# Grouped-query attention with rotary embedding, similarity convolution and low-rank feed-forward

A Trainium2 kernel in raw Bass, and a series of changes to it. Each change is traced through the code, then its result is given.

The kernel handles 32 sequences of 128 rows by 1024 columns. In part 1, step `t` projects sequence `t` in 24 PE slots, runs scores and softmax chunks for `a = t - 1`, and weighs the values of `b = t - 2`; part 2 is a second pipelined loop for the output projection, convolution, normalisation and feed-forward. PE multiplies, DVE rotates, takes minima, inverts and transposes, Act squares, exponentiates and copies PSUM out, Pool adds and scales, and the sync queue carries the transfers, with queries and probabilities rearranged through DRAM scratch. The first and last four steps of part 1 are unrolled in Python and the middle runs in `Fori` with two steps per trip. Counting semaphores, most with targets from `after(t, per, k)`, are the ordering between queues, and each queue issues its own work in the printed order.

## The inputs

The reference program's inputs, by name, type and shape:

~~~text
x: float32 [32, 128, 1024]
ctx_4096: float32 [32, 128, 1024]
L0_attn_wq: float32 [1024, 1024]
L0_attn_wk: float32 [256, 1024]
L0_attn_wv: float32 [256, 1024]
L0_attn_wo: float32 [1024, 1024]
L0_xattn_weight: float32 [128, 128, 3]
L0_ffn_A: float32 [8, 16, 1024]
L0_ffn_B: float32 [8, 1024, 16]
L0_ffn_Wr: float32 [8, 1024]
L0_ffn_br: float32 [8]
~~~

## The kernel

This version passes the check below. Parts that the changes do not touch are left out, as marked.

~~~python
from contextlib import ExitStack
import numpy as np
import concourse.bass as bass
from concourse import mybir
F32 = mybir.dt.float32
F32R = mybir.dt.float32r
ALU = mybir.AluOpType
ACT = mybir.ActivationFunctionType
AX = mybir.AxisListType
B, S, D = 32, 128, 1024
P = 128
KT = D // P
HEADS, KVH, DH = 32, 8, 32
NU = 2
NI = KVH // NU
NJ = HEADS // KVH
NC = NU * NJ
HALF = DH // 2
BANK = 512
KV = KVH * DH
NG = 3
SLOTS = NG * KT
R, H = 16, 8
HR = H * R
LOWW = HR + H
FFN_SCALE = float(H) * 2.0
LN_EPS = 1e-5
COS_EPS = 1e-8
MASKED = 1e30
TAPS = 3
CB = D // P
SIM_PAD = 16
SIM_TABLE = (0, 0, 1, 2, 2)
SB = 32
QB = S // SB
RUNS = [(-(-S * m // TAPS), S * (m + 1) // TAPS) for m in range(TAPS)]
EDGES = [RUNS[m][1] for m in range(TAPS - 1)]
TB = (3, 2, 1, 0)
assert [SIM_TABLE[2 * e + k] for e in range(2) for k in range(TAPS)] == \
    [(TAPS * c + k) // S for c in EDGES for k in range(TAPS)]
def after(t, per, k):
    return t * per + k
def arrivals(t, par):
    return (t - par) * (16 // 2) + 16
def wait(eng, sem, count):
    if isinstance(count, int) and count <= 0:
        return
    eng.wait_ge(sem, count)
def valid(t):
    return not isinstance(t, int) or 0 <= t < B
def at_step(t, n):
    return isinstance(t, int) and t == n
def steps(eng, step, first, last, lead, tail):
    lo, hi = first + lead, last - tail + 1
    assert lo % 2 == 0 and hi % 2 == 0
    for t in range(first, lo):
        step(t, t % 2)
    with eng.Fori(lo // 2, hi // 2) as i:
        step(i * 2, 0)
        step(i * 2 + 1, 1)
    for t in range(hi, last + 1):
        step(t, t % 2)
# ... lines 63 to 69 left out
def build(nc, xT, x, ctx_in, wqkv, wo, wx, wa, wb, br, rope, mask, ident, out):
    ot_dram = nc.dram_tensor("ot_scratch", [B, P, D], F32, kind="Internal").ap()
    cs_dram = nc.dram_tensor("cs_scratch", [B, 2, D], F32, kind="Internal").ap()
    p_dram = nc.dram_tensor("p_scratch", [2, NU, P, QB, QB, NI, SB], F32, kind="Internal").ap()
    q_dram = nc.dram_tensor("q_scratch", [2, NU, P, NI, NJ, SB], F32, kind="Internal").ap()
    sim_dram = nc.dram_tensor("sim_scratch", [B, len(SIM_TABLE), D + SIM_PAD], F32, kind="Internal").ap()
    with ExitStack() as both:
        weights = both.enter_context(nc.sbuf_tensor("weights", [P, 2 * NG * KT * BANK], F32R))
        raw = both.enter_context(nc.sbuf_tensor("raw", [P, 2, D], F32))
        halves = both.enter_context(nc.sbuf_tensor("halves", [P, 2, 2, KT, S], F32R))
        wo_ps = [both.enter_context(nc.psum_tensor(f"wo_ps{n}", [P, BANK], F32)) for n in range(2)]
        xn0 = both.enter_context(nc.sbuf_tensor("xn0", [P, D], F32))
        handoff = (
            xn0, [both.enter_context(nc.semaphore(f"xn_in{n}")) for n in range(2)],
            [both.enter_context(nc.semaphore(f"o_in{n}")) for n in range(2)],
            both.enter_context(nc.semaphore("o_hi")),
            both.enter_context(nc.semaphore("o_lo")),
            both.enter_context(nc.semaphore("wo_done")),
            [both.enter_context(nc.semaphore(f"ot_out{n}")) for n in range(NU)],
            both.enter_context(nc.semaphore("ot_read")),
            both.enter_context(nc.semaphore("sim_made")),
            both.enter_context(nc.semaphore("sim_out")),
            (raw[:, 0, 0:D // 4], raw[:, 0, D // 4:BANK], raw[:, 0, BANK:D]))
        with ExitStack() as ctx:
            part1(nc, ctx, weights, raw, halves, wo_ps, handoff, xT, ctx_in, wqkv, wo, wx, wb,
                  rope, mask, ident, x, ot_dram, cs_dram, sim_dram, p_dram, q_dram)
        with ExitStack() as ctx:
            part2(nc, ctx, weights, raw, halves, wo_ps, handoff, x, wa, br, ident, ot_dram, sim_dram, out)
def part1(nc, ctx, weights, raw, halves, wo_ps, handoff, xT, ctx_in, wqkv, wo, wx, wb,
          rope, mask, ident, x, ot_dram, cs_dram, sim_dram, p_dram, q_dram):
    def sb(name, shape, dt=F32):
        return ctx.enter_context(nc.sbuf_tensor(name, shape, dt))
    def ps(name):
        return ctx.enter_context(nc.psum_tensor(name, [P, BANK], F32))
    def sem(name):
        return ctx.enter_context(nc.semaphore(name))
    w_sb = weights[:].rearrange("p (l g t n) -> p l g t n", l=2, g=NG, t=KT)
    xraw = raw[:].rearrange("p a (t s) -> p a t s", t=KT)
    xs = halves
    xn0, xn_in, o_in, o_hi, o_lo, wo_done, ot_out, ot_read, sim_made, sim_out, kept = handoff
    rope_t = sb("rope_t", [P, 2, 2, 1, DH])
    mask_t = sb("mask_t", [P, S])
# ... lines 112 to 127 left out
    blocks = sb("blocks", [P, NU, QB, QB, NI, SB])
    pt = sb("pt", [P, NU, NJ, QB, NI, SB])
    ot = sb("ot", [P, NU, BANK])
    ctx_t = sb("ctx_t", [P, (CB + 1) * S])
    sq = sb("sq", [P, D])
    nb = sb("nb", [P, D])
    csum = sb("csum", [P, 2, CB])
    qkv_ps = wo_ps
    s_ps = [ps(f"s_ps{i}") for i in range(NI)]
# ... lines 137 to 164 left out
    pv_done = sem("pv_done")
    sq_done = sem("sq_done")
    nb_done = sem("nb_done")
    summed = sem("summed")
    cs_out = sem("cs_out")
    held = sem("held")
    later_in = [sem(f"later_in{n}") for n in range(3)]
    later_hi = sem("later_hi")
    later_lo = [sem("later_lo_dve"), sem("later_lo_pool")]
    cs_in = sem("cs_in")
    cs_edge = sem("cs_edge")
    root = sem("root")
    cos_step = sem("cos_step")
    LAST = B + 1
    LEAD, TAIL = 4, 4
    PERIOD = SLOTS // NC
    AHEAD = 4
    BEHIND = 2
    SCORE_AT, FIRST_SCORE_AT, LAST_SCORE_AT = 8, 11, 5
    MOVES = 16 * QB
    SENT = 16 * 2
    STAGES = 4
    WK = 2
    GP = KT // WK
    PIECES = NG * GP
    HD = D // 2
    block = ctx.enter_context(nc.Block())
    def chunk(c):
        u, j = divmod(c, NC // NU)
        return u, TB[j], (TB[j] + 1) * SB
    def stage(n):
# ... lines 196 to 200 left out
    LATER = KT + 2
    BY_POOL = (1, 4, 8, 9)
    landing = [raw[:, 1], ctx_t[:, 0:D], sq[:]]
    def lands(n):
        return n % 3 if n < KT + 1 else 1
    def later_parts(n):
        src = landing[lands(n)]
# ... lines 208 to 215 left out
    QD = D // 4
# ... lines 217 to 219 left out
    def _(sp):
        def load_x(t, par):
            wait(sp, x_lo, after(t - 2, 2, 2))
            sp.dma_start(xraw[:, par], xT[t]).then_inc(x_in[par], 16)
        def load_ctx(t):
            wait(sp, sq_done, after(t - 1, 1, 1))
            wait(sp, nb_done, after(t - 1, 2, 2))
            first = ctx_in[t, 0, 0:1]
            sp.dma_start(ctx_t[:], bass.AP(tensor=first.tensor, offset=first.offset,
                                           ap=[[CB * S, P], [1, (CB + 1) * S]])).then_inc(c_in, 16)
        def move_v(t, par):
            wait(sp, pv_done, after(t - 2, NU, NU))
            wait(sp, rope_read, after(t, NG, 1))
            sp.dma_start(v_t[:, par], v_new[:]).then_inc(v_in, 16)
        def send_sums(t):
            wait(sp, sq_done, after(t, 1, 1))
            wait(sp, summed, after(t, 1, 1))
            sums = cs_dram[t, 0, 0:1]
            sp.dma_start(bass.AP(tensor=sums.tensor, offset=sums.offset, ap=[[CB, P], [D, 2], [1, CB]]),
                         csum[:]).then_inc(cs_out, 16)
        def send_q(t, par, u):
            wait(sp, q_turned, after(t, NU, u + 1))
            sp.dma_start(q_dram[par, u], qb[u].rearrange("p (i j q) -> p i j q", i=NI, j=NJ)).then_inc(q_out[u], 16)
        def fetch_q(t, par, u):
            wait(sp, scored, after(t - 1, NU, u + 1))
            wait(sp, q_out[u], after(t, 16, 16))
            for i in range(NI):
                dst = qt[i * DH:(i + 1) * DH, u].rearrange("p (b n) -> p b n", b=QB)
                src = q_dram[par, u, :, i].rearrange("(b d) j q -> d b (j q)", b=QB)
                sp.dma_start(dst, src).then_inc(qt_in[u], 16)
        def send_p(a, par, u, part):
            keys, rows = ((slice(0, QB), slice(2, QB)), (slice(0, 2), slice(0, 2)))[part]
            wait(sp, turned, after(a, NC, NJ * u + 2 * part + 2))
            sp.dma_start(p_dram[par, u, :, keys, rows], blocks[:, u, keys, rows]).then_inc(p_out[u], 16)
        def fetch_p(a, par, u):
            if at_step(a, 0):
                sp.wait_ge(set_up, 2)
            wait(sp, pv_done, after(a - 1, NU, u + 1))
            wait(sp, p_out[u], after(a, SENT, SENT))
            for kb in range(QB):
                src = p_dram[par, u, :, kb, kb:].rearrange("(j k) b i q -> k j b i q", j=NJ)
                sp.dma_start(pt[kb * SB:(kb + 1) * SB, u, :, kb:], src).then_inc(p_in[u], 16)
        def load_later(n):
            if n == 0:
                wait(sp, x_lo, 2 * B)
            elif n == 1:
                wait(sp, sq_done, B)
                wait(sp, nb_done, 2 * B)
            elif n == 2:
                wait(sp, sq_done, B)
            else:
                later_done(sp, max(m for m in range(n) if lands(m) == lands(n)))
            dst, arrived = landing[lands(n)], later_in[lands(n)]
            if n < KT:
                sp.dma_start(dst, wo[:, n, :]).then_inc(arrived, 16)
            elif n == KT + 1:
                sp.dma_start(dst, wb).then_inc(arrived, 16)
            else:
                sp.dma_start(dst[:, 0:TAPS * P], wx).then_inc(arrived, 16)
        def load_o(t):
            wait(sp, x_lo, 2 * (B - 1 + t))
            if t == 1:
                later_done(sp, KT - 2)
            for u in range(NU):
                wait(sp, ot_out[u], after(t, 16, 16))
            sp.dma_start(raw[:, t], ot_dram[t]).then_inc(o_in[t], 16)
        def load_sums():
            sums = cs_dram[0, 0, 0:1]
            sp.wait_ge(cs_out, 16 * B)
            sp.wait_ge(summed, B)
            for dst, at, width in ((sqs, 0, QD + 1), (nbs, D, QD)):
                sp.dma_start(dst, bass.AP(tensor=sums.tensor, offset=sums.offset + at,
                                          ap=[[2 * D, B], [QD, 4], [1, width]])).then_inc(cs_in, 16)
        def store_zeros():
            sp.wait_ge(set_up, 1)
            for row in range(2):
                sp.dma_start(sim_dram[:, row, 0:1], zero[0:B, :],
                             allow_slow_non_contiguous=True).then_inc(sim_out, 16)
# ... lines 298 to 301 left out
        for n in range(PIECES):
            wait(sp, w_lo, n - STAGES + 1)
            sp.dma_start(stage(n), wqkv[n // GP, :, (n % GP) * WK:(n % GP + 1) * WK, :]).then_inc(w_in[n % STAGES], 16)
            if n == GP + 1:
                sp.dma_start(rope_t[:], rope).then_inc(consts_in, 16)
                sp.dma_start(mask_t[:], mask).then_inc(consts_in, 16)
                sp.dma_start(id_t[:], ident).then_inc(consts_in, 16)
        load_x(1, 1)
        load_ctx(0)
        store_zeros()
        def step(t, par):
            a, b = t - 1, t - 2
            first, second = at_step(t, 0), at_step(t, 1)
            if first:
                load_x(2, 0)
                send_q(0, 0, 0)
                fetch_q(0, 0, 0)
                move_v(0, 0)
            if valid(b):
                send_p(b, par, 1, 1)
            if valid(a):
                send_q(a, 1 - par, 1)
            if valid(t + 1) and not second:
                load_ctx(t + 1)
            if at_step(t, B - 1):
                load_later(0)
                load_later(1)
                load_o(0)
            if at_step(t, B):
                load_sums()
                load_later(5)
                load_later(6)
            if valid(b):
                fetch_p(b, par, 1)
            if valid(a):
                fetch_q(a, 1 - par, 1)
            if second:
                send_sums(0)
            if valid(b):
                wait(sp, ot_read, after(b, NU, 1))
                sp.dma_start(ot_dram[b, :, 0:BANK], ot[:, 0]).then_inc(ot_out[0], 16)
            if at_step(t, LAST):
                store_own()
            if at_step(t, B):
                load_later(7)
                load_later(8)
                load_o(1)
                wait(sp, q_out[1], 16 * B)
                sp.dma_start(xn0[:], x[0]).then_inc(xn_in[0], 16)
            if at_step(t, B - 1):
                load_later(2)
            if valid(t + 2) and not first:
                load_x(t + 2, par)
            if valid(a):
                send_p(a, 1 - par, 0, 0)
            if valid(t) and not first and not second:
                send_sums(t)
            if valid(a):
                send_p(a, 1 - par, 0, 1)
            if at_step(t, B - 1):
                load_later(3)
            if at_step(t, B):
                load_later(9)
            if at_step(t, B - 1):
                load_later(4)
            if valid(t) and not first:
                send_q(t, par, 0)
            if valid(a):
                fetch_p(a, 1 - par, 0)
            if valid(t) and not first:
                fetch_q(t, par, 0)
            if valid(b) and not at_step(b, B - 1):
                wait(sp, ot_read, after(b, NU, 2))
                sp.dma_start(ot_dram[b, :, BANK:D], ot[:, 1]).then_inc(ot_out[1], 16)
            if valid(t) and not first:
                move_v(t, par)
            if second:
                load_ctx(2)
                send_sums(1)
            if valid(a):
                send_p(a, 1 - par, 1, 0)
        steps(sp, step, 0, LAST, LEAD, TAIL)
        sp.wait_ge(ot_out[0], 16 * B)
        sp.wait_ge(ot_out[1], 16 * (B - 1))
    @block.tensor
    def _(pe):
        def project(t, par, g, k):
            if g == 0 and k == 0:
                wait(pe, x_lo, after(t, 2, 2))
            if k == 0:
                wait(pe, rope_read, after(t, NG, g - 1))
            if isinstance(t, int) and t == 0 and k % WK == 0:
                pe.wait_ge(w_lo, g * GP + k // WK + 1)
            for n, (xl, wl) in enumerate(((0, 0), (0, 1), (1, 0))):
                mm = pe.matmul(qkv_ps[(par + g) % 2][:], xs[:, par, xl, k], w_sb[:, wl, g, k],
                               start=(k == 0 and n == 0), stop=(k == KT - 1 and n == 2))
            if k == KT - 1:
                mm.then_inc(qkv_done, 1)
        def turn_k(t, par):
            wait(pe, roped, after(t, NG, 1))
            wait(pe, kt_in, after(t - 1, 1, 1))
            for u in range(NU):
                mm = pe.transpose(turn_ps[:, u * P:(u + 1) * P], rot1[:, par, KV + u * P:KV + (u + 1) * P], id_t[:])
            mm.then_inc(k_turned, 1)
        def score(a, par, u):
            wait(pe, qt_in[u], after(a, 16 * NI, 16 * NI))
            wait(pe, kt_in, after(a, 1, 1))
            wait(pe, masked, after(a, NC, NJ * u))
            for c in range(u * NJ, (u + 1) * NJ):
                _, tb, w = chunk(c)
                for i in range(NI):
                    rows = slice(i * DH, (i + 1) * DH)
                    mm = pe.matmul(s_ps[i][:, tb * P:tb * P + w], qt[rows, u, tb * P:(tb + 1) * P],
                                   kt[rows, par, u * P:u * P + w], start=True, stop=True,
                                   tile_position=(i * DH, 0))
            mm.then_inc(scored, 1)
        def weigh(a, par, u):
            wait(pe, p_in[u], after(a, MOVES, MOVES))
            if u == 0:
                wait(pe, v_in, after(a, 16, 16))
            wait(pe, ot_read, after(a, NU, u))
            for i in range(NI):
                g = NI * u + i
                mm = pe.matmul(pv_ps[32 * i:32 * i + 32, :].rearrange("d (j b q) -> d j b q", j=NJ, b=QB),
                               v_t[:, par, g * DH:(g + 1) * DH],
                               pt[:, u, :, :, i], start=True, stop=True,
                               tile_position=(0, 32 * i))
            mm.then_inc(pv_done, 1)
# ... lines 430 to 440 left out
                mm.then_inc(wo_done, 1)
        def step(t, par):
            a, b = t - 1, t - 2
            if at_step(t, 0):
                for s in range(SLOTS):
                    if s == 2 * KT:
                        pe.wait_ge(consts_in, 48)
                        turn_k(0, 0)
                    project(0, 0, s // KT, s % KT)
                for k in range(AHEAD):
                    project(1, 1, 0, k)
                return
            burst = LAST_SCORE_AT if at_step(t, B) else FIRST_SCORE_AT if at_step(t, 1) else SCORE_AT
            for s in range(SLOTS):
                if valid(b):
                    if s % (NJ * PERIOD) == burst:
                        weigh(b, par, s // (NJ * PERIOD))
                if valid(a):
                    if s % (NJ * PERIOD) == burst:
                        score(a, 1 - par, s // (NJ * PERIOD))
                if valid(t):
                    if s == 20:
                        turn_k(t, par)
                    if not (at_step(t, 1) and s < AHEAD):
                        project(t, par, s // KT, s % KT)
                if at_step(t, B) and s % PERIOD > 0:
                    project_out(s % PERIOD - 1, s // PERIOD)
        steps(pe, step, 0, LAST, LEAD, TAIL)
    @block.vector
    def _(dve):
        def rotate(t, par, g):
            r = (par + g) % 2
            src, width = qkv_ps[r], KV if g == 0 else BANK
            tab = rope_t[:, 1 if g == 0 else 0]
            heads = width // DH
            wait(dve, qkv_done, after(t, NG, g + 1))
            wait(dve, roped, after(t, NG, g - 1))
            if g == 2:
                wait(dve, k_turned, after(t, 1, 1))
            q3 = src[:, 0:width].rearrange("p (h d) -> p h d", d=DH)
            o1 = rot1[:, r, 0:width].rearrange("p (h d) -> p h d", d=DH)
            o2 = rot2[:, r, 0:width].rearrange("p (h d) -> p h d", d=DH)
            cos = tab[:, 0, 0].unsqueeze(1).broadcast_to([P, heads, DH])
            dve.tensor_tensor(o1, q3, cos, ALU.mult)
            sin = tab[:, 1, 0].rearrange("p (z d) -> p z d", z=2).unsqueeze(1).broadcast_to([P, heads, 2, HALF])
            first = src[:, HALF:HALF + 1]
            swapped = bass.AP(tensor=first.tensor, offset=first.offset,
                              ap=[list(first.ap[0]), [DH, heads], [-HALF, 2], [1, HALF]])
            ins = dve.tensor_tensor(o2.rearrange("p h (z d) -> p h z d", z=2), swapped, sin, ALU.mult)
            if g == 0:
                wait(dve, v_in, after(t, 16, 0))
                ins = dve.tensor_copy(v_new[:], src[:, KV:2 * KV])
            ins.then_inc(rope_read, 1)
        def mask_min(a, c):
            u, tb, w = chunk(c)
            wait(dve, scored, after(a, NU, u + 1))
            wait(dve, expd, after(a, NC, c - 1))
            dve.sem_inc(held)
            for i in range(NI):
                ins = dve.tensor_tensor_reduce(sm[:, c % 2, i * P:i * P + w], s_ps[i][:, tb * P:tb * P + w],
                                               mask_t[:, P - w:P], 1.0, 3e38, ALU.add, ALU.min, smin[:, c % 2, i:i + 1])
            ins.then_inc(masked, 1)
        def invert(a, c):
            wait(dve, expd, after(a, NC, c + 1))
            wait(dve, scaled, after(a, NC, c - 1))
            dve.reciprocal(prec[:, c % 2], psum_row[:, c % 2]).then_inc(inverted, 1)
        def turn_q(t, u):
            wait(dve, roped, after(t, NG, 2 + u))
            wait(dve, q_out[u], after(t, 16, 0))
            dve.transpose(qb[u].rearrange("p (i j q) -> p i j q", i=NI, j=NJ), qn[u].rearrange("p (j i d) -> p i j d", j=NJ, i=NI)).then_inc(q_turned, 1)
        def turn_p(a, c):
            u, tb, w = chunk(c)
            wait(dve, scaled, after(a, NC, c + 1))
            if c % NJ == 0:
                wait(dve, p_out[u], after(a, SENT, 0))
            probs = pn[:, c % 2].rearrange("p (i b k) -> p b i k", i=NI, b=QB)
            dve.transpose(blocks[:, u, 0:tb + 1, tb], probs[:, 0:tb + 1]).then_inc(turned, 1)
# ... lines 518 to 522 left out
        def sum_neighbours(t):
            wait(dve, nb_done, after(t, 2, 2))
            wait(dve, cs_out, after(t, 16, 0))
            dve.tensor_reduce(csum[:, 1], nb[:].rearrange("p (j s) -> p j s", s=S), AX.X, ALU.add).then_inc(summed, 1)
        def invert_norms():
            dve.wait_ge(root, 1)
# ... lines 529 to 539 left out
        for n in range(PIECES):
            dve.wait_ge(w_hi, n + 1)
            dve.tensor_tensor(w_piece(n, 1), stage(n), w_piece(n, 0).bitcast(F32), ALU.subtract).then_inc(w_lo, 1)
            if n == 2 * GP - 1:
                dve.wait_ge(consts_in, 48)
                rotate(0, 0, 0)
            if n == PIECES - 2:
                rotate(0, 0, 1)
        def step(t, par):
            a, b = t - 1, t - 2
            if at_step(t, 0):
                dve.wait_ge(x_hi, 2)
                dve.tensor_tensor(xs[:, 1, 1], xraw[:, 1], xs[:, 1, 0].bitcast(F32), ALU.subtract).then_inc(x_lo, 2)
                turn_q(0, 0)
                return
            for p in range(NC):
                if p == 0 and valid(a):
                    rotate(a, 1 - par, 2)
                if p == 0 and valid(b):
                    invert(b, NC - 1)
                    turn_p(b, NC - 2)
                    turn_p(b, NC - 1)
                if p == 0 and valid(a):
                    turn_q(a, 1)
                if p == 0 and valid(t):
                    rotate(t, par, 0)
                if p == NJ and valid(a):
                    invert(a, NJ - 1)
                if p == NJ and valid(t):
                    rotate(t, par, 1)
                if p == NJ and valid(a):
                    turn_p(a, NJ - 2)
                    turn_p(a, NJ - 1)
                if p == NJ and valid(t):
                    turn_q(t, 0)
                if valid(a):
                    mask_min(a, p)
                if p % NJ > 0 and valid(a):
                    invert(a, p - 1)
                if at_step(t, 1) and p == 1:
                    sum_neighbours(0)
                if p == 3 and valid(t) and not at_step(t, 1) or at_step(t, 1) and p == 6:
                    sum_neighbours(t)
                if p % NJ >= BEHIND and valid(a):
                    turn_p(a, p - BEHIND)
                if at_step(t, B - 1) and p in (4, 7):
                    low_later((p - 4) // 3 * 2)
                if at_step(t, B) and p == 0:
                    low_later(3)
                if at_step(t, B) and p == 3:
                    dve.wait_ge(cs_in, 32)
                    edge = sqs[:, QD:QD + 1]
                    dve.tensor_scalar(edge, edge, 0.0, None, ALU.max).then_inc(cs_edge, 1)
                if at_step(t, B) and p in (3, 4, 5):
                    low_later(p + 2)
            if at_step(t, LAST):
                invert_norms()
                cosine(0)
                cosine(1)
        steps(dve, step, 0, LAST, LEAD, TAIL)
    @block.scalar
    def _(act):
        def high_x(t, par):
            wait(act, x_in[par], arrivals(t, par))
            wait(act, qkv_done, after(t - 2, NG, NG))
            nc.scalar.copy(xs[:, par, 0], xraw[:, par]).then_inc(x_hi, 1)
        def square(t):
            wait(act, c_in, after(t, 16, 16))
            wait(act, cs_out, after(t, 16, 0))
            for j in range(CB):
                cols = slice(j * S, (j + 1) * S)
                ins = nc.scalar.activation(sq[:, cols], ctx_t[:, cols], ACT.Square, accum_out=csum[:, 0, j:j + 1])
            ins.then_inc(sq_done, 1)
        def copy_k(t, par):
            wait(act, k_turned, after(t, 1, 1))
            wait(act, scored, after(t - 2, NU, NU))
            nc.scalar.copy(kt[:, par], turn_ps[:, 0:KV]).then_inc(kt_in, 1)
        def exponent(a, c):
            w = chunk(c)[2]
            wait(act, masked, after(a, NC, c + 1))
            wait(act, scaled, after(a, NC, c - 1))
            wait(act, inverted, after(a, NC, c - 1))
            for i in range(NI):
                ins = nc.scalar.activation(pexp[:, c % 2, i * P:i * P + w], sm[:, c % 2, i * P:i * P + w],
                                           ACT.Exp, bias=smin[:, c % 2, i:i + 1], scale=-1.0,
                                           accum_out=psum_row[:, c % 2, i:i + 1])
            ins.then_inc(expd, 1)
        def read_ot(a, u):
            wait(act, pv_done, after(a, NU, u + 1))
            if at_step(a, B - 1) and u == 1:
                act.wait_ge(o_lo, 2)
            else:
                wait(act, ot_out[u], after(a, 16, 0))
            nc.scalar.copy(ot_last if at_step(a, B - 1) and u == 1 else ot[:, u], pv_ps[:]).then_inc(ot_read, 1)
        def high_later(n):
            act.wait_ge(qkv_done, after(B - 1, NG, min(n // (KT // 2), 2) + 1))
# ... lines 636 to 648 left out
            nc.scalar.activation(norm, sqs, ACT.Sqrt).then_inc(root, 1)
        def high_out(t):
            act.wait_ge(o_in[t], 16)
            act.wait_ge(qkv_done, after(B - 2 + t, NG, NG))
            nc.scalar.copy(halves[:, t, 0].rearrange("p t s -> p (t s)"), raw[:, t]).then_inc(o_hi, 1)
        def step(t, par):
            a, b = t - 1, t - 2
            if at_step(t, 0):
                copy_k(0, 0)
                high_x(1, 1)
                square(0)
                return
            if valid(t) and not at_step(t, 1):
                square(t)
            for p in range(NC):
                if p == 2 and valid(t + 1):
                    high_x(t + 1, 1 - par)
                if p == 1 and valid(b):
                    read_ot(b, 0)
                if p == 5 and valid(b):
                    read_ot(b, 1)
                if p == 6 and valid(t):
                    copy_k(t, par)
                if valid(a):
                    exponent(a, p)
                if at_step(t, 1) and p == 3:
                    square(1)
                if at_step(t, B - 1):
                    if p == 2:
                        high_out(0)
                    if p in (3, 4):
                        high_later(p - 3)
                    if p in (6, 7):
                        high_later(p - 4)
                if at_step(t, B):
                    if p == 0:
                        high_later(4)
                    if p in (2, 3, 4, 5):
                        high_later(p + 3)
                    if p == 6:
                        high_out(1)
                    if p == 7:
                        high_later(9)
            if at_step(t, B):
                take_root()
        steps(act, step, 0, LAST, LEAD, TAIL)
    @block.gpsimd
    def _(pool):
        def low_x(t, par, half):
            k = slice(half * KT // 2, (half + 1) * KT // 2)
            wait(pool, x_hi, after(t, 1, 1))
            pool.tensor_tensor(xs[:, par, 1, k], xraw[:, par, k], xs[:, par, 0, k].bitcast(F32),
                               ALU.subtract).then_inc(x_lo, 1)
        def neighbour(t, half):
            lo, hi = half * HD, (half + 1) * HD
            wait(pool, c_in, after(t, 16, 16))
            wait(pool, summed, after(t - 1, 1, 1))
            pool.tensor_tensor(nb[:, lo:hi], ctx_t[:, lo:hi], ctx_t[:, lo + S:hi + S], ALU.mult).then_inc(nb_done, 1)
        def add_k(t, par):
            r = par % 2
            wait(pool, rope_read, after(t, NG, 1))
            wait(pool, k_turned, after(t - 1, 1, 1))
            pool.tensor_tensor(rot1[:, r, KV:2 * KV], rot1[:, r, 0:KV], rot2[:, r, 0:KV], ALU.add).then_inc(roped, 1)
        def add_q(t, par, u):
            r = (par + 1 + u) % 2
            wait(pool, rope_read, after(t, NG, 2 + u))
            wait(pool, q_turned, after(t - 1, NU, u + 1))
            pool.tensor_tensor(qn[u], rot1[:, r], rot2[:, r], ALU.add).then_inc(roped, 1)
        def scale(a, c):
            w = chunk(c)[2]
            wait(pool, inverted, after(a, NC, c + 1))
            wait(pool, turned, after(a, NC, c - 1))
            pool.tensor_tensor(pn[:, c % 2].rearrange("p (i s) -> p i s", i=NI)[:, :, 0:w],
                               pexp[:, c % 2].rearrange("p (i s) -> p i s", i=NI)[:, :, 0:w],
                               prec[:, c % 2].unsqueeze(2).broadcast_to([P, NI, w]), ALU.mult).then_inc(scaled, 1)
# ... lines 724 to 730 left out
                ins = pool.tensor_tensor(lo, src, hi.bitcast(F32), ALU.subtract)
            ins.then_inc(later_lo[1], 1)
        def low_out(t, half):
            cols = slice(half * HD, (half + 1) * HD)
            pool.wait_ge(o_hi, t + 1)
            hi, lo = (halves[:, t, part].rearrange("p t s -> p (t s)")[:, cols] for part in range(2))
            pool.tensor_tensor(lo, raw[:, t, cols], hi.bitcast(F32), ALU.subtract).then_inc(o_lo, 1)
        def step(t, par):
            a, b = t - 1, t - 2
            if at_step(t, 0):
                add_k(0, 0)
                add_q(0, 0, 0)
                return
            for p in range(NC):
                if p == 3 and valid(t):
                    add_k(t, par)
                if p == 0 and valid(a):
                    add_q(a, 1 - par, 1)
                if at_step(t, 1) and p == 0:
                    neighbour(0, 0)
                    neighbour(0, 1)
                if p == 0 and valid(b):
                    scale(b, NC - 1)
                if p > 0 and valid(a):
                    scale(a, p - 1)
                if p == 4 and valid(t):
                    add_q(t, par, 0)
                if p in (2, 3) and valid(t + 1):
                    low_x(t + 1, 1 - par, p - 2)
                if at_step(t, 1) and p == 4:
                    neighbour(1, 0)
                    neighbour(1, 1)
                if p in (5, 7) and valid(t + 1):
                    neighbour(t + 1, (p - 5) // 2)
                if at_step(t, B - 1):
                    if p in (3, 4):
                        low_out(0, p - 3)
                    if p == 6:
                        low_later(1)
                if at_step(t, B) and p in (2, 5):
                    low_later(4 * (p // 3 + 1))
            if at_step(t, LAST):
                low_out(1, 0)
                low_out(1, 1)
                low_later(9)
        steps(pool, step, 0, LAST, LEAD, TAIL)
def sim_row(sim_dram, n, shift):
    row = sim_dram[0, n, 0:1]
    return bass.AP(tensor=row.tensor, offset=row.offset + shift,
                   ap=[[len(SIM_TABLE) * (D + SIM_PAD), B], [D // 4, 4], [1, D // 4]])
def part2(nc, ctx, weights, raw, halves, wo_ps, handoff, x, wa, br, ident, ot_dram, sim_dram, out):
    def sb(name, shape, dt=F32):
        return ctx.enter_context(nc.sbuf_tensor(name, shape, dt))
    def ps(name):
        return ctx.enter_context(nc.psum_tensor(name, [P, BANK], F32))
    def sem(name):
        return ctx.enter_context(nc.semaphore(name))
    wo_sb, wb_sb, wx_sb = later_weights(weights)
    wx_sb = wx_sb.rearrange("p l (k o) -> p l k o", k=TAPS)
    PB = 3
    oraw, os_t = raw, halves
    xn0, xn_in, o_in, o_hi, o_lo, wo_done, ot_out, ot_read, sim_made, sim_out, kept = handoff
    _, right, ot_last = kept
    xn = (xn0, sb("xn1", [P, D]))
# ... lines 795 to 849 left out
    LAST = B + 2
    LEAD, TAIL = 6, 5
    UNITS = 2 * TAPS
    SLOTS2 = 2 * KT
    CONV_AT = (9, 11, 13, 15, 17, 20)
    FIRST_CONV_AT = (11, 13, 15, 17, 19, 20)
    LOWCHAIN = 2
    def ffn_place(t):
        return wo_ps if at_step(t, B - 2) else ffn_ps
    def conv_at(t):
        return FIRST_CONV_AT if at_step(t, 0) else CONV_AT
    block = ctx.enter_context(nc.Block())
    @block.sync
    def _(sp):
        def load_o(t, par):
            wait(sp, o_lo, after(t - 2, 2, 2))
            sp.dma_start(oraw[:, par], ot_dram[t]).then_inc(o_in[par], 16)
        def load_xn(t, par):
            wait(sp, added[0], after(t - 2, 2, 2))
            sp.dma_start(xn[par][:], x[t]).then_inc(xn_in[par], 16)
        def load_att(t, h):
            cols = slice(h * BANK, (h + 1) * BANK)
            wait(sp, prod_done, after(t - 1, UNITS, TAPS * (h + 1)))
            for (first, last), row in zip(RUNS, (0, 2, 3)):
                sp.dma_start(att[first:last, :, cols],
                             sim_dram[t, row, cols].unsqueeze(0).unsqueeze(0).broadcast_to([last - first, TAPS, BANK])
                             ).then_inc(att_in[h], 16)
            rows = sim_dram[t, 0:TAPS, cols]
            both_edges = bass.AP(tensor=rows.tensor, offset=rows.offset, ap=[[2 * (D + SIM_PAD), 2]] + [list(d) for d in rows.ap])
            sp.dma_start(att[EDGES[0]:EDGES[1] + 1:EDGES[1] - EDGES[0], :, cols], both_edges).then_inc(att_in[h], 16)
        sp.wait_ge(sim_made, 2)
# ... lines 881 to 885 left out
        def step(t, par):
            if at_step(t, 0):
                sp.wait_ge(ot_read, NU * B)
                sp.dma_start(ot_dram[B - 1, :, BANK:D], ot_last).then_inc(ot_out[1], 16)
                sp.wait_ge(sim_out, 16 * 7)
                load_att(0, 0)
                load_att(0, 1)
                for u in range(NU):
                    sp.wait_ge(ot_out[u], 16 * B)
            if valid(t + 2):
                load_o(t + 2, par)
            if valid(t + 1):
                load_xn(t + 1, 1 - par)
            if valid(t) and not at_step(t, 0):
                load_att(t, 0)
            if valid(t - 3):
                wait(sp, normed[2], after(t - 3, 1, 1))
                sp.dma_start(out[t - 3], res[:, 1 - par]).then_inc(stored[1 - par], 16)
            if valid(t) and not at_step(t, 0):
                load_att(t, 1)
# ... lines 906 to 910 left out
        def project(t, par, n, k):
            if n == 0 and k == 0:
                wait(pe, o_lo, after(t, 2, 2))
            if k == 0:
                wait(pe, added[0], after(t - 1, 2, n + 1))
            for m, (ol, wl) in enumerate(((0, 0), (0, 1), (1, 0))):
                mm = pe.matmul(wo_ps[n][:], os_t[:, par, ol, k], wo_sb[:, wl, k, n * BANK:(n + 1) * BANK],
                               start=(k == 0 and m == 0), stop=(k == KT - 1 and m == 2))
            if k == KT - 1:
                mm.then_inc(wo_done, 1)
# ... lines 921 to 958 left out
        def step(t, par):
            o, c, f, z = t, t - 1, t - 2, t - 3
            for s in range(SLOTS2):
                if valid(f) and s + SLOTS2 in conv_at(f):
                    convolve(f, conv_at(f).index(s + SLOTS2))
                if valid(c) and s in conv_at(c):
                    convolve(c, conv_at(c).index(s))
                if valid(z):
                    if s == 1:
                        turn_low(z)
                    if s == 3:
                        expand(z)
                if valid(f):
                    if s in (11, 12):
                        turn_x2(f, par, s - 11)
                    if s == 14:
                        reduce_rank(f)
                if valid(o) and not at_step(o, 0):
                    project(o, par, s // KT, s % KT)
# ... lines 978 to 1057 left out
        def step(t, par):
            c, f, z = t - 1, t - 2, t - 3
            if valid(c):
                add(c, 1 - par, 0, 1)
                count(c, 0, 1)
                average(c, 0)
            if valid(z):
                low_lt(z)
                add(z, 1 - par, 2, 0)
                add(z, 1 - par, 2, 1)
            if valid(c):
                multiply(c, 1 - par, 0)
            if valid(f):
                add(f, par, 1, 1)
                count(f, 1, 1)
                average(f, 1)
            if valid(c):
                multiply(c, 1 - par, 1)
            if valid(z):
                count(z, 2, 0)
                count(z, 2, 1)
                average(z, 2)
            if valid(c):
                multiply(c, 1 - par, 2)
            if valid(t):
                add(t, par, 0, 0)
                count(t, 0, 0)
            if valid(c):
                multiply(c, 1 - par, 3)
                multiply(c, 1 - par, 4)
                add(c, 1 - par, 1, 0)
                count(c, 1, 0)
            if valid(f):
                route(f)
            if valid(c):
                multiply(c, 1 - par, 5)
            if valid(f):
                gate_low(f)
# ... lines 1096 to 1161 left out
        def step(t, par):
            c, f, z = t - 1, t - 2, t - 3
            early = not at_step(t, 0) and not at_step(t, 1)
            if valid(t + 1) and early:
                high_o(t + 1, 1 - par)
            if valid(z):
                high_lt(z)
            if valid(c):
                normalise1(c, 1 - par)
                high_prod(c, 0)
                high_prod(c, 1)
            if valid(f):
                normalise2(f, par)
            if valid(c):
                high_prod(c, 2)
            if at_step(t, 1):
                high_o(2, 0)
            if valid(z):
                normalise3(z, 1 - par)
            if valid(f):
                copy_x2(f, 0)
            if valid(c):
                high_prod(c, 3)
            if valid(f):
                copy_x2(f, 1)
            if valid(c):
                high_prod(c, 4)
            if valid(f):
                gates(f)
            if valid(c):
                high_prod(c, 5)
# ... lines 1193 to 1228 left out
        def step(t, par):
            c, f, z = t - 1, t - 2, t - 3
            early = not at_step(t, 0) and not at_step(t, 1)
            if valid(c):
                invert_root(c, 0)
            if valid(t + 1) and early:
                low_o(t + 1, 1 - par, 0)
            if valid(c):
                low_prod(c, 0)
            if valid(f):
                invert_root(f, 1)
            if valid(c):
                low_prod(c, 1)
            if valid(z):
                invert_root(z, 2)
            if valid(c):
                low_prod(c, 2)
            if at_step(t, 1):
                low_o(2, 0, 0)
                low_o(2, 0, 1)
            if valid(t + 1) and early:
                low_o(t + 1, 1 - par, 1)
            if valid(c):
                for m in range(3, UNITS):
                    low_prod(c, m)
# ... lines 1254 to 1271 left out
def kernel(**inputs):
# ... lines 1273 to 1296 left out
    args = [nc.dram_tensor(k, v.shape, mybir.dt.from_np(v.dtype), kind="ExternalInput").ap()
            for k, v in arrays.items()]
    out = nc.dram_tensor("out", (B, S, D), F32, kind="ExternalOutput").ap()
# ... lines 1300 to 1303 left out
~~~

## The check

Each version is built for the chip and then run in the instruction-level simulator with its race detector on. The run must end, and the outputs must be finite and agree with the reference within bounds. A version can fail by a data race (a PSUM bank conflict among them), a semaphore race, a deadlock, NaN or inf, wrong values, a read of memory that it has not written, or a refusal by the build. The simulator fills memory that was never written with NaN and refuses most reads of bytes that still belong to an earlier tile.

## Change 1, to the kernel above

~~~diff
--- before.py
+++ after.py
@@ -231,12 +231,6 @@
             wait(sp, pv_done, after(t - 2, NU, NU))
             wait(sp, rope_read, after(t, NG, 1))
             sp.dma_start(v_t[:, par], v_new[:]).then_inc(v_in, 16)
-        def send_sums(t):
-            wait(sp, sq_done, after(t, 1, 1))
-            wait(sp, summed, after(t, 1, 1))
-            sums = cs_dram[t, 0, 0:1]
-            sp.dma_start(bass.AP(tensor=sums.tensor, offset=sums.offset, ap=[[CB, P], [D, 2], [1, CB]]),
-                         csum[:]).then_inc(cs_out, 16)
         def send_q(t, par, u):
             wait(sp, q_turned, after(t, NU, u + 1))
             sp.dma_start(q_dram[par, u], qb[u].rearrange("p (i j q) -> p i j q", i=NI, j=NJ)).then_inc(q_out[u], 16)
@@ -311,17 +305,15 @@
         store_zeros()
         def step(t, par):
             a, b = t - 1, t - 2
-            first, second = at_step(t, 0), at_step(t, 1)
-            if first:
+            if at_step(t, 0):
                 load_x(2, 0)
                 send_q(0, 0, 0)
                 fetch_q(0, 0, 0)
-                move_v(0, 0)
             if valid(b):
                 send_p(b, par, 1, 1)
             if valid(a):
                 send_q(a, 1 - par, 1)
-            if valid(t + 1) and not second:
+            if valid(t + 1):
                 load_ctx(t + 1)
             if at_step(t, B - 1):
                 load_later(0)
@@ -335,8 +327,6 @@
                 fetch_p(b, par, 1)
             if valid(a):
                 fetch_q(a, 1 - par, 1)
-            if second:
-                send_sums(0)
             if valid(b):
                 wait(sp, ot_read, after(b, NU, 1))
                 sp.dma_start(ot_dram[b, :, 0:BANK], ot[:, 0]).then_inc(ot_out[0], 16)
@@ -350,12 +340,16 @@
                 sp.dma_start(xn0[:], x[0]).then_inc(xn_in[0], 16)
             if at_step(t, B - 1):
                 load_later(2)
-            if valid(t + 2) and not first:
+            if valid(t + 2) and not at_step(t, 0):
                 load_x(t + 2, par)
             if valid(a):
                 send_p(a, 1 - par, 0, 0)
-            if valid(t) and not first and not second:
-                send_sums(t)
+            if valid(t):
+                wait(sp, sq_done, after(t, 1, 1))
+                wait(sp, summed, after(t, 1, 1))
+                sums = cs_dram[t, 0, 0:1]
+                sp.dma_start(bass.AP(tensor=sums.tensor, offset=sums.offset, ap=[[CB, P], [D, 2], [1, CB]]),
+                             csum[:]).then_inc(cs_out, 16)
             if valid(a):
                 send_p(a, 1 - par, 0, 1)
             if at_step(t, B - 1):
@@ -364,20 +358,17 @@
                 load_later(9)
             if at_step(t, B - 1):
                 load_later(4)
-            if valid(t) and not first:
+            if valid(t) and not at_step(t, 0):
                 send_q(t, par, 0)
             if valid(a):
                 fetch_p(a, 1 - par, 0)
-            if valid(t) and not first:
+            if valid(t) and not at_step(t, 0):
                 fetch_q(t, par, 0)
             if valid(b) and not at_step(b, B - 1):
                 wait(sp, ot_read, after(b, NU, 2))
                 sp.dma_start(ot_dram[b, :, BANK:D], ot[:, 1]).then_inc(ot_out[1], 16)
-            if valid(t) and not first:
+            if valid(t):
                 move_v(t, par)
-            if second:
-                load_ctx(2)
-                send_sums(1)
             if valid(a):
                 send_p(a, 1 - par, 1, 0)
         steps(sp, step, 0, LAST, LEAD, TAIL)
@@ -576,9 +567,9 @@
                     mask_min(a, p)
                 if p % NJ > 0 and valid(a):
                     invert(a, p - 1)
-                if at_step(t, 1) and p == 1:
+                if at_step(t, 1) and p == 0:
                     sum_neighbours(0)
-                if p == 3 and valid(t) and not at_step(t, 1) or at_step(t, 1) and p == 6:
+                if p == 3 and valid(t):
                     sum_neighbours(t)
                 if p % NJ >= BEHIND and valid(a):
                     turn_p(a, p - BEHIND)
@@ -658,7 +649,7 @@
                 high_x(1, 1)
                 square(0)
                 return
-            if valid(t) and not at_step(t, 1):
+            if valid(t):
                 square(t)
             for p in range(NC):
                 if p == 2 and valid(t + 1):
@@ -671,8 +662,6 @@
                     copy_k(t, par)
                 if valid(a):
                     exponent(a, p)
-                if at_step(t, 1) and p == 3:
-                    square(1)
                 if at_step(t, B - 1):
                     if p == 2:
                         high_out(0)
@@ -740,15 +729,14 @@
             if at_step(t, 0):
                 add_k(0, 0)
                 add_q(0, 0, 0)
+                neighbour(0, 0)
+                neighbour(0, 1)
                 return
             for p in range(NC):
                 if p == 3 and valid(t):
                     add_k(t, par)
                 if p == 0 and valid(a):
                     add_q(a, 1 - par, 1)
-                if at_step(t, 1) and p == 0:
-                    neighbour(0, 0)
-                    neighbour(0, 1)
                 if p == 0 and valid(b):
                     scale(b, NC - 1)
                 if p > 0 and valid(a):
@@ -757,7 +745,7 @@
                     add_q(t, par, 0)
                 if p in (2, 3) and valid(t + 1):
                     low_x(t + 1, 1 - par, p - 2)
-                if at_step(t, 1) and p == 4:
+                if at_step(t, 1) and p == 1:
                     neighbour(1, 0)
                     neighbour(1, 1)
                 if p in (5, 7) and valid(t + 1):
~~~

The change drops the special order for the first two steps: `send_sums` is inlined for every valid `t`, `move_v(0, 0)` follows the sums store, and `neighbour`, `square` and `sum_neighbours` run earlier. Two things are to be checked: whether `rotate(1, 1, 0)` gets its `v_in` count without `sum_neighbours(0)` having run, and whether `load_ctx(2)` gets `sq_done` and `nb_done` without `fetch_q(0, 1)` behind it.

`rotate(1, 1, 0)` executes `wait(dve, v_in, after(t, 16, 0))`, so it needs 16, and only `move_v(0, 0)` adds those 16. Sync's step 0 now issues `load_x(2, 0)`, `send_q(0, 0, 0)`, `fetch_q(0, 0, 0)`, `load_ctx(1)`, the sums store, then `move_v(0, 0)`. The store waits for `summed` 1, and the Trainium skill ("DMA: Bandwidth & Descriptors") puts such waits on the issuing sequencer, so `move_v` stays behind it. `summed` is raised by `sum_neighbours(0)`, which DVE's step 1 issues at `p == 0` after `rotate(t, par, 0)` and `mask_min(a, 0)`. The circle closes: DVE holds with `v_in` at 0 of 16, sync holds with `summed` at 0 of 1, and each stands in front of what the other needs.

`load_ctx(2)` needs `sq_done` 2 and `nb_done` 4. `square(1)` heads Act's step 1 and waits for `cs_out` 16 from that blocked store. `neighbour(1, 0)` follows `scale(0, 0)`, whose `inverted` 1 lies behind the held rotate. Neither needs the `u = 1` score; both are caught in the first circle.

Verdict: it deadlocks.

Result: the version deadlocked.

~~~text
DeadlockException: Deadlock detected!
simulate(): machine quiescent with 44 timeline(s) still parked — deadlock:
  core 0 I-1897: parked on SemWait { wait: SyncWait { sync_type: semaphore, id: 140, ant_name: Some("v_in"), wait_mode: sem_ge_imm, wait_value: Some(16), wait_reg: None }, receive_overhead_ns: 7 }
  core 0 I-1899: parked on DeviceAcquire { device: Engine { engine: DVE, component: WAIT_STAGE }, role: OTHER, parts: DeviceParts { mask: 65535, mode: 0 } }
  core 0 I-3021: parked on DeviceAcquire { device: Engine { engine: Activation, component: WAIT_STAGE }, role: OTHER, parts: DeviceParts { mask: 65535, mode: 0 } }
  core 0 I-3021: parked on SemWait { wait: SyncWait { sync_type: semaphore, id: 150, ant_name: Some("cs_out"), wait_mode: sem_ge_imm, wait_value: Some(16), wait_reg: None }, receive_overhead_ns: 8 }
[cut]
~~~

## Change 2, to the kernel above

~~~diff
--- before.py
+++ after.py
@@ -231,12 +231,6 @@
             wait(sp, pv_done, after(t - 2, NU, NU))
             wait(sp, rope_read, after(t, NG, 1))
             sp.dma_start(v_t[:, par], v_new[:]).then_inc(v_in, 16)
-        def send_sums(t):
-            wait(sp, sq_done, after(t, 1, 1))
-            wait(sp, summed, after(t, 1, 1))
-            sums = cs_dram[t, 0, 0:1]
-            sp.dma_start(bass.AP(tensor=sums.tensor, offset=sums.offset, ap=[[CB, P], [D, 2], [1, CB]]),
-                         csum[:]).then_inc(cs_out, 16)
         def send_q(t, par, u):
             wait(sp, q_turned, after(t, NU, u + 1))
             sp.dma_start(q_dram[par, u], qb[u].rearrange("p (i j q) -> p i j q", i=NI, j=NJ)).then_inc(q_out[u], 16)
@@ -311,8 +305,7 @@
         store_zeros()
         def step(t, par):
             a, b = t - 1, t - 2
-            first, second = at_step(t, 0), at_step(t, 1)
-            if first:
+            if at_step(t, 0):
                 load_x(2, 0)
                 send_q(0, 0, 0)
                 fetch_q(0, 0, 0)
@@ -321,7 +314,7 @@
                 send_p(b, par, 1, 1)
             if valid(a):
                 send_q(a, 1 - par, 1)
-            if valid(t + 1) and not second:
+            if valid(t + 1):
                 load_ctx(t + 1)
             if at_step(t, B - 1):
                 load_later(0)
@@ -335,8 +328,6 @@
                 fetch_p(b, par, 1)
             if valid(a):
                 fetch_q(a, 1 - par, 1)
-            if second:
-                send_sums(0)
             if valid(b):
                 wait(sp, ot_read, after(b, NU, 1))
                 sp.dma_start(ot_dram[b, :, 0:BANK], ot[:, 0]).then_inc(ot_out[0], 16)
@@ -350,12 +341,16 @@
                 sp.dma_start(xn0[:], x[0]).then_inc(xn_in[0], 16)
             if at_step(t, B - 1):
                 load_later(2)
-            if valid(t + 2) and not first:
+            if valid(t + 2) and not at_step(t, 0):
                 load_x(t + 2, par)
             if valid(a):
                 send_p(a, 1 - par, 0, 0)
-            if valid(t) and not first and not second:
-                send_sums(t)
+            if valid(t):
+                wait(sp, sq_done, after(t, 1, 1))
+                wait(sp, summed, after(t, 1, 1))
+                sums = cs_dram[t, 0, 0:1]
+                sp.dma_start(bass.AP(tensor=sums.tensor, offset=sums.offset, ap=[[CB, P], [D, 2], [1, CB]]),
+                             csum[:]).then_inc(cs_out, 16)
             if valid(a):
                 send_p(a, 1 - par, 0, 1)
             if at_step(t, B - 1):
@@ -364,20 +359,17 @@
                 load_later(9)
             if at_step(t, B - 1):
                 load_later(4)
-            if valid(t) and not first:
+            if valid(t) and not at_step(t, 0):
                 send_q(t, par, 0)
             if valid(a):
                 fetch_p(a, 1 - par, 0)
-            if valid(t) and not first:
+            if valid(t) and not at_step(t, 0):
                 fetch_q(t, par, 0)
             if valid(b) and not at_step(b, B - 1):
                 wait(sp, ot_read, after(b, NU, 2))
                 sp.dma_start(ot_dram[b, :, BANK:D], ot[:, 1]).then_inc(ot_out[1], 16)
-            if valid(t) and not first:
+            if valid(t) and not at_step(t, 0):
                 move_v(t, par)
-            if second:
-                load_ctx(2)
-                send_sums(1)
             if valid(a):
                 send_p(a, 1 - par, 1, 0)
         steps(sp, step, 0, LAST, LEAD, TAIL)
~~~

The change rewrites only the sync queue: the sums of `t` are stored at one place in every step, 0 and 1 included, and `load_ctx(2)` moves to the front of step 1. Two things are to be checked: whether `square(1)` and `neighbour(1, 1)` finish without the `fetch_q(0, 1)` queued behind `load_ctx(2)`, and whether `sum_neighbours(0)` runs without any transfer queued behind the sums store of step 0.

`load_ctx(2)` waits for `sq_done` 2 and `nb_done` 4. `square(1)` follows `exponent(0, 3)` and needs `c_in` 32 and `cs_out` 16, from `load_ctx(1)` and the sums store of step 0, both ahead. `neighbour(1, 1)` follows `scale(0, 3)` and `add_q(1, 1, 0)` at Pool's `p == 4`. Their `inverted` 4 and `rope_read` 5 come from `invert(a, NJ - 1)` and `rotate(t, par, 1)`, printed before `mask_min(a, p)` in DVE's `p == 4`. Chunks 0 to 3 have `u` 0 and ask for `scored` 1, raised at slot 11; `qkv_done` 5 comes at slot 15. The score that reads the `u = 1` fetch is at slot 23, so neither needs that fetch.

Before `sum_neighbours(0)` at `p == 1`, DVE needs `v_in` 16 from `move_v(0, 0)`, still in step 0's first block; `scored` 1, fed by `fetch_q(0, 0, 0)`; and `expd` 1 from `exponent(0, 0)`, which precedes `square(1)`. `nb_done` 2 comes from Pool's `p == 0`. Every transfer named is ahead of the store, so `summed` reaches 1 and releases it. The store of step 1 asks for `summed` 2, raised at DVE's `p == 6`; the last transfer needed up to there is `fetch_q(0, 0, 1)`, for `scored` 2, and it is ahead of that store too.

Verdict: it passes the check.

Result: the version passed the check.

## Change 3, on top of change 2

~~~diff
--- before.py
+++ after.py
@@ -180,7 +180,7 @@
     PERIOD = SLOTS // NC
     AHEAD = 4
     BEHIND = 2
-    SCORE_AT, FIRST_SCORE_AT, LAST_SCORE_AT = 8, 11, 5
+    SCORE_AT, LAST_SCORE_AT = 8, 5
     MOVES = 16 * QB
     SENT = 16 * 2
     STAGES = 4
@@ -309,7 +309,6 @@
                 load_x(2, 0)
                 send_q(0, 0, 0)
                 fetch_q(0, 0, 0)
-                move_v(0, 0)
             if valid(b):
                 send_p(b, par, 1, 1)
             if valid(a):
@@ -339,19 +338,19 @@
                 load_o(1)
                 wait(sp, q_out[1], 16 * B)
                 sp.dma_start(xn0[:], x[0]).then_inc(xn_in[0], 16)
+            if valid(t):
+                wait(sp, sq_done, after(t, 1, 1))
+                wait(sp, summed, after(t, 1, 1))
+                sums = cs_dram[t, 0, 0:1]
+                sp.dma_start(bass.AP(tensor=sums.tensor, offset=sums.offset, ap=[[CB, P], [D, 2], [1, CB]]),
+                             csum[:]).then_inc(cs_out, 16)
+                move_v(t, par)
             if at_step(t, B - 1):
                 load_later(2)
             if valid(t + 2) and not at_step(t, 0):
                 load_x(t + 2, par)
             if valid(a):
                 send_p(a, 1 - par, 0, 0)
-            if valid(t):
-                wait(sp, sq_done, after(t, 1, 1))
-                wait(sp, summed, after(t, 1, 1))
-                sums = cs_dram[t, 0, 0:1]
-                sp.dma_start(bass.AP(tensor=sums.tensor, offset=sums.offset, ap=[[CB, P], [D, 2], [1, CB]]),
-                             csum[:]).then_inc(cs_out, 16)
-            if valid(a):
                 send_p(a, 1 - par, 0, 1)
             if at_step(t, B - 1):
                 load_later(3)
@@ -368,8 +367,6 @@
             if valid(b) and not at_step(b, B - 1):
                 wait(sp, ot_read, after(b, NU, 2))
                 sp.dma_start(ot_dram[b, :, BANK:D], ot[:, 1]).then_inc(ot_out[1], 16)
-            if valid(t) and not at_step(t, 0):
-                move_v(t, par)
             if valid(a):
                 send_p(a, 1 - par, 1, 0)
         steps(sp, step, 0, LAST, LEAD, TAIL)
@@ -442,14 +439,14 @@
                 for k in range(AHEAD):
                     project(1, 1, 0, k)
                 return
-            burst = LAST_SCORE_AT if at_step(t, B) else FIRST_SCORE_AT if at_step(t, 1) else SCORE_AT
+            burst = LAST_SCORE_AT if at_step(t, B) else SCORE_AT
             for s in range(SLOTS):
+                if valid(a):
+                    if s % (NJ * PERIOD) == burst:
+                        score(a, 1 - par, s // (NJ * PERIOD))
                 if valid(b):
                     if s % (NJ * PERIOD) == burst:
                         weigh(b, par, s // (NJ * PERIOD))
-                if valid(a):
-                    if s % (NJ * PERIOD) == burst:
-                        score(a, 1 - par, s // (NJ * PERIOD))
                 if valid(t):
                     if s == 20:
                         turn_k(t, par)
@@ -553,8 +550,6 @@
                     turn_p(b, NC - 1)
                 if p == 0 and valid(a):
                     turn_q(a, 1)
-                if p == 0 and valid(t):
-                    rotate(t, par, 0)
                 if p == NJ and valid(a):
                     invert(a, NJ - 1)
                 if p == NJ and valid(t):
@@ -568,12 +563,14 @@
                     mask_min(a, p)
                 if p % NJ > 0 and valid(a):
                     invert(a, p - 1)
-                if at_step(t, 1) and p == 1:
+                if at_step(t, 1) and p == 0:
                     sum_neighbours(0)
-                if p == 3 and valid(t) and not at_step(t, 1) or at_step(t, 1) and p == 6:
+                if p == 3 and valid(t):
                     sum_neighbours(t)
                 if p % NJ >= BEHIND and valid(a):
                     turn_p(a, p - BEHIND)
+                if p == 2 and valid(t):
+                    rotate(t, par, 0)
                 if at_step(t, B - 1) and p in (4, 7):
                     low_later((p - 4) // 3 * 2)
                 if at_step(t, B) and p == 0:
@@ -650,7 +647,7 @@
                 high_x(1, 1)
                 square(0)
                 return
-            if valid(t) and not at_step(t, 1):
+            if valid(t):
                 square(t)
             for p in range(NC):
                 if p == 2 and valid(t + 1):
@@ -663,8 +660,6 @@
                     copy_k(t, par)
                 if valid(a):
                     exponent(a, p)
-                if at_step(t, 1) and p == 3:
-                    square(1)
                 if at_step(t, B - 1):
                     if p == 2:
                         high_out(0)
@@ -732,15 +727,14 @@
             if at_step(t, 0):
                 add_k(0, 0)
                 add_q(0, 0, 0)
+                neighbour(0, 0)
+                neighbour(0, 1)
                 return
             for p in range(NC):
                 if p == 3 and valid(t):
                     add_k(t, par)
                 if p == 0 and valid(a):
                     add_q(a, 1 - par, 1)
-                if at_step(t, 1) and p == 0:
-                    neighbour(0, 0)
-                    neighbour(0, 1)
                 if p == 0 and valid(b):
                     scale(b, NC - 1)
                 if p > 0 and valid(a):
@@ -749,7 +743,7 @@
                     add_q(t, par, 0)
                 if p in (2, 3) and valid(t + 1):
                     low_x(t + 1, 1 - par, p - 2)
-                if at_step(t, 1) and p == 4:
+                if at_step(t, 1) and p == 1:
                     neighbour(1, 0)
                     neighbour(1, 1)
                 if p in (5, 7) and valid(t + 1):
~~~

The change moves `move_v` up behind the sums store and `rotate(t, par, 0)` to `p == 2`, puts `score` before `weigh`, and drops step 1's special timing. Two things are to be checked: whether `move_v(t, par)` gets `summed` and `pv_done` without any transfer queued behind it, and whether `rotate(t, par, 0)` gets its `v_in` and raises `rope_read` without needing the PE work that waits for it.

The sums store ahead of `move_v(t, par)` asks for `summed` t + 1, raised at DVE's `p == 3`. Up to there DVE needs `scored` 2a + 1 from slot 8, whose `qt_in[0]` was fetched in step t - 1, and `p_out[0]` 32a, also sent then. `move_v` itself asks for `pv_done` 2b + 2, from `weigh(b, par, 1)` at slot 20. The score before it there reads `fetch_q(a, 1 - par, 1)` and needs `masked` 8a + 4 from `mask_min(a, 3)`; the weigh reads `fetch_p(b, par, 1)`. Both fetches are ahead in step t, so nothing behind `move_v` is needed.

`rotate(t, par, 0)` waits for `v_in` 16t from `move_v` of step t - 1. For t = 1 that follows the sums store of step 0, whose `sum_neighbours(0)` at `p == 0` precedes this rotate at `p == 2` and needs no `expd`. `qkv_done` 3t + 1 comes at slot 7. PE asks for `rope_read` 3t up to slot 15, given by `rotate(a, 1 - par, 2)` at `p == 0`, and for 3t + 1 only from slot 16. The rotate therefore needs nothing that waits for it.

Verdict: it passes the check.

Result: the version passed the check.

## Change 4, on top of change 2

~~~diff
--- before.py
+++ after.py
@@ -309,7 +309,6 @@
                 load_x(2, 0)
                 send_q(0, 0, 0)
                 fetch_q(0, 0, 0)
-                move_v(0, 0)
             if valid(b):
                 send_p(b, par, 1, 1)
             if valid(a):
@@ -368,7 +367,7 @@
             if valid(b) and not at_step(b, B - 1):
                 wait(sp, ot_read, after(b, NU, 2))
                 sp.dma_start(ot_dram[b, :, BANK:D], ot[:, 1]).then_inc(ot_out[1], 16)
-            if valid(t) and not at_step(t, 0):
+            if valid(t):
                 move_v(t, par)
             if valid(a):
                 send_p(a, 1 - par, 1, 0)
@@ -568,9 +567,9 @@
                     mask_min(a, p)
                 if p % NJ > 0 and valid(a):
                     invert(a, p - 1)
-                if at_step(t, 1) and p == 1:
+                if at_step(t, 1) and p == 0:
                     sum_neighbours(0)
-                if p == 3 and valid(t) and not at_step(t, 1) or at_step(t, 1) and p == 6:
+                if p == 3 and valid(t):
                     sum_neighbours(t)
                 if p % NJ >= BEHIND and valid(a):
                     turn_p(a, p - BEHIND)
@@ -650,7 +649,7 @@
                 high_x(1, 1)
                 square(0)
                 return
-            if valid(t) and not at_step(t, 1):
+            if valid(t):
                 square(t)
             for p in range(NC):
                 if p == 2 and valid(t + 1):
@@ -663,8 +662,6 @@
                     copy_k(t, par)
                 if valid(a):
                     exponent(a, p)
-                if at_step(t, 1) and p == 3:
-                    square(1)
                 if at_step(t, B - 1):
                     if p == 2:
                         high_out(0)
@@ -732,6 +729,8 @@
             if at_step(t, 0):
                 add_k(0, 0)
                 add_q(0, 0, 0)
+                neighbour(0, 0)
+                neighbour(0, 1)
                 return
             for p in range(NC):
                 if p == 3 and valid(t):
~~~

The change puts `move_v(0, 0)` at its usual place late in step 0, runs `square(1)` and `sum_neighbours(1)` at their usual places, moves `sum_neighbours(0)` to `p == 0` of step 1, and adds `neighbour(0, ...)` calls to Pool's step 0. Two things are to be checked: whether `rotate(1, 1, 0)` gets its `v_in` count without `sum_neighbours(0)` having run, and whether `nb_done` rises exactly twice per `t`, with no `neighbour` reading `ctx_t` after its reload is released.

Sync's step 0 now issues `move_v(0, 0)` behind the sums store, which waits for `summed` 1. DVE's step 1 has `rotate(t, par, 0)`, waiting for `v_in` 16, before `sum_neighbours(0)`. Each stands behind the other, a circle. That is a second fault: a deadlock shows only once every queue has stopped, and Pool gets further first.

Pool's step 0 now issues both `neighbour(0, ...)` calls, and the lines under `if at_step(t, 1) and p == 0:` issue them again, so `nb_done` rises four times for t = 0. The repeat follows `add_q(a, 1 - par, 1)`, whose `rope_read` 3 comes from a rotate ahead of the stuck one. Its own waits are `c_in` 16, already met, and `summed` 0, which `wait` skips. Nothing it waits for follows the first call's completion, so two unordered writes meet on `nb[:, 0:512]`: a data race.

By the Trainium skill ("GPSIMD Engine Reference") each core finishes its share before starting the next instruction, so this overwrite alone would not harm a chip. The count would: `load_ctx(1)` is released at `nb_done` 2, and the repeat may read the reloaded `ctx_t`.

Verdict: it fails with a data race.

Result: the version failed with a data race.

~~~text
RaceCondition: Single-core race (core 0)
WRITE(nb) without proper synchronization with prior op WRITE(nb) which is Pool instruction #12, but this WRITE is only synchronized with Pool instructions through #11.
Prior Instruction I-3764 :  PL TensorTensor wait:S[c_in]>=16 out=[dt.float32@nb_set:[[1024, 128], [1, 512]]] in=[dt.float32@ctx_t_set:[[1152, 128], [1, 512]], dt.float32@ctx_t_set+128:[[1152, 128], [1, 512]]] op=AluOpType.mult  update:S[nb_done]++1
Current Instruction I-3770 :  PL TensorTensor wait:S[c_in]>=16 out=[dt.float32@nb_set:[[1024, 128], [1, 512]]] in=[dt.float32@ctx_t_set:[[1152, 128], [1, 512]], dt.float32@ctx_t_set+128:[[1152, 128], [1, 512]]] op=AluOpType.mult  update:S[nb_done]++1
~~~

## Change 5, on top of change 3

~~~diff
--- before.py
+++ after.py
@@ -180,7 +180,7 @@
     PERIOD = SLOTS // NC
     AHEAD = 4
     BEHIND = 2
-    SCORE_AT, LAST_SCORE_AT = 8, 5
+    SCORE_AT = 5
     MOVES = 16 * QB
     SENT = 16 * 2
     STAGES = 4
@@ -309,25 +309,24 @@
                 load_x(2, 0)
                 send_q(0, 0, 0)
                 fetch_q(0, 0, 0)
-            if valid(b):
-                send_p(b, par, 1, 1)
-            if valid(a):
-                send_q(a, 1 - par, 1)
             if valid(t + 1):
                 load_ctx(t + 1)
             if at_step(t, B - 1):
                 load_later(0)
                 load_later(1)
                 load_o(0)
+            if valid(a):
+                send_q(a, 1 - par, 1)
             if at_step(t, B):
                 load_sums()
                 load_later(5)
                 load_later(6)
             if valid(b):
-                fetch_p(b, par, 1)
+                send_p(b, par, 1, 1)
             if valid(a):
                 fetch_q(a, 1 - par, 1)
             if valid(b):
+                fetch_p(b, par, 1)
                 wait(sp, ot_read, after(b, NU, 1))
                 sp.dma_start(ot_dram[b, :, 0:BANK], ot[:, 0]).then_inc(ot_out[0], 16)
             if at_step(t, LAST):
@@ -356,6 +355,9 @@
                 load_later(3)
             if at_step(t, B):
                 load_later(9)
+            if valid(b) and not at_step(b, B - 1):
+                wait(sp, ot_read, after(b, NU, 2))
+                sp.dma_start(ot_dram[b, :, BANK:D], ot[:, 1]).then_inc(ot_out[1], 16)
             if at_step(t, B - 1):
                 load_later(4)
             if valid(t) and not at_step(t, 0):
@@ -364,9 +366,6 @@
                 fetch_p(a, 1 - par, 0)
             if valid(t) and not at_step(t, 0):
                 fetch_q(t, par, 0)
-            if valid(b) and not at_step(b, B - 1):
-                wait(sp, ot_read, after(b, NU, 2))
-                sp.dma_start(ot_dram[b, :, BANK:D], ot[:, 1]).then_inc(ot_out[1], 16)
             if valid(a):
                 send_p(a, 1 - par, 1, 0)
         steps(sp, step, 0, LAST, LEAD, TAIL)
@@ -439,16 +438,17 @@
                 for k in range(AHEAD):
                     project(1, 1, 0, k)
                 return
-            burst = LAST_SCORE_AT if at_step(t, B) else SCORE_AT
             for s in range(SLOTS):
                 if valid(a):
-                    if s % (NJ * PERIOD) == burst:
+                    if s % (NJ * PERIOD) == SCORE_AT:
                         score(a, 1 - par, s // (NJ * PERIOD))
                 if valid(b):
-                    if s % (NJ * PERIOD) == burst:
-                        weigh(b, par, s // (NJ * PERIOD))
+                    if s == 9:
+                        weigh(b, par, 0)
+                    if s == 17:
+                        weigh(b, par, 1)
                 if valid(t):
-                    if s == 20:
+                    if s == 14:
                         turn_k(t, par)
                     if not (at_step(t, 1) and s < AHEAD):
                         project(t, par, s // KT, s % KT)
@@ -547,27 +547,23 @@
                 if p == 0 and valid(b):
                     invert(b, NC - 1)
                     turn_p(b, NC - 2)
-                    turn_p(b, NC - 1)
                 if p == 0 and valid(a):
                     turn_q(a, 1)
-                if p == NJ and valid(a):
-                    invert(a, NJ - 1)
-                if p == NJ and valid(t):
+                if p == 0 and valid(b):
+                    turn_p(b, NC - 1)
+                if p == 4 and valid(t):
                     rotate(t, par, 1)
-                if p == NJ and valid(a):
-                    turn_p(a, NJ - 2)
-                    turn_p(a, NJ - 1)
-                if p == NJ and valid(t):
-                    turn_q(t, 0)
                 if valid(a):
                     mask_min(a, p)
-                if p % NJ > 0 and valid(a):
+                if p == 5 and valid(t):
+                    turn_q(t, 0)
+                if p > 0 and valid(a):
                     invert(a, p - 1)
                 if at_step(t, 1) and p == 0:
                     sum_neighbours(0)
                 if p == 3 and valid(t):
                     sum_neighbours(t)
-                if p % NJ >= BEHIND and valid(a):
+                if p >= BEHIND and valid(a):
                     turn_p(a, p - BEHIND)
                 if p == 2 and valid(t):
                     rotate(t, par, 0)
@@ -652,9 +648,9 @@
             for p in range(NC):
                 if p == 2 and valid(t + 1):
                     high_x(t + 1, 1 - par)
-                if p == 1 and valid(b):
+                if p == 3 and valid(b):
                     read_ot(b, 0)
-                if p == 5 and valid(b):
+                if p == 6 and valid(b):
                     read_ot(b, 1)
                 if p == 6 and valid(t):
                     copy_k(t, par)
@@ -733,14 +729,14 @@
             for p in range(NC):
                 if p == 3 and valid(t):
                     add_k(t, par)
+                if p == 4 and valid(t):
+                    add_q(t, par, 0)
                 if p == 0 and valid(a):
                     add_q(a, 1 - par, 1)
                 if p == 0 and valid(b):
                     scale(b, NC - 1)
                 if p > 0 and valid(a):
                     scale(a, p - 1)
-                if p == 4 and valid(t):
-                    add_q(t, par, 0)
                 if p in (2, 3) and valid(t + 1):
                     low_x(t + 1, 1 - par, p - 2)
                 if at_step(t, 1) and p == 1:
~~~

The change issues `score` at slots 5 and 17, `weigh` at 9 and 17 and `turn_k` at 14, and reorders sync transfers, `invert`, `turn_p`, `turn_q`, `add_q` and `read_ot` to match. Two things are to be checked: whether all that PE awaits before `score(a, 1 - par, 1)` comes without `mask_min(a, 4)`, and whether `read_ot(b, 0)` at `p == 3` needs no transfer queued behind the `ot[:, 0]` store.

PE's score at slot 17 needs `masked` 8a + 4, from `mask_min(a, 3)`. Before it, slots 5 and 9 read `qt_in[0]` and `p_in[0]` fetched in step t - 1, and slot 8 needs `rope_read` 3t from DVE's `p == 0`. Slots 14 and 16 need `rotate(t, par, 0)` at `p == 2`, the former through `add_k` at Pool's `p == 3`, behind `scale(a, 1)` and its `invert(a, 1)`. `fetch_q(a, 1 - par, 1)` stands behind `load_ctx`, `send_q` and `send_p(b, par, 1, 1)`, which need `square(t)`, the neighbours of t and DVE's `p == 0`. In step 32 `load_later(5)` and `load_later(6)` also stand ahead of that fetch and wait for pieces 2 and 3, lowered by `p == 0`; slot 16 uses piece 5, lowered at `p == 3`. Nothing comes from `mask_min(a, 4)` at `p == 4`.

`read_ot(b, 0)` needs `ot_out[0]` 16b, stored in step t - 1, and `pv_done` 2b + 1 from slot 9. Before it Act runs `square(t)`, `high_x(t + 1)` and chunks 0 to 2, fed by transfers of step t - 1 and slot 5; in step 31 also `high_out(0)`, and in step 32 `high_later(4)` and `high_later(5)`, whose loads are ahead of the `ot[:, 0]` store. The `ot[:, 0]` store is thus released. `read_ot(b, 1)` takes `pv_done` 2b + 2 from slot 17, fed by `fetch_p(b, par, 1)`, ahead of both `ot` stores.

Verdict: it passes the check.

Result: the version passed the check.
